# Ordering of the delta-time tile rotation in the shared projection and scan stream of a fused two-layer selective-scan kernel

A Trainium2 kernel in Tile, reviewed for correctness before it was run.

## The reference

~~~python
import numpy as np
import jax
import jax.numpy as jnp
def _softmax(x, axis=-1):
    return jax.nn.softmax(x, axis=axis)
def _gelu(x):
    return jax.nn.gelu(x, approximate=True)
def _silu(x):
    return jax.nn.silu(x)
def _sigmoid(x):
    return jax.nn.sigmoid(x)
def _layernorm(x, axis=-1, eps=1e-5):
    m = jnp.mean(x, axis=axis, keepdims=True)
    v = jnp.var(x, axis=axis, keepdims=True)
    return (x - m) / jnp.sqrt(v + eps)
def _scatter_add(tgt, idx, src, axis=0):
    return tgt.at[idx].add(src)
def _segment_sum(src, seg, n):
    return jax.ops.segment_sum(src, seg, n)
kernel_name = 'mk_conv_preact_d2_conv_nhwc192_eefcff'
def setup_inputs(seed: int = 0):
    np.random.seed(seed)
    _w = jnp.asarray
    def _rec_inputs():
        import jax
        import jax.numpy as jnp
        _gk = jax.random.key(seed)
        x = -0.0005058 + 1 * jax.random.normal(jax.random.fold_in(_gk, 1), (8, 48, 48, 192), jnp.float32)
        return x
    x = _rec_inputs()
    def _L0_conv_setup():
        import jax, jax.numpy as jnp
        import numpy as np
        B, H, W = (8, 48, 48)
        D_MODEL, D_STATE, SSM_RATIO, K = (192, 16, 2.0, 4)
        D_INNER = int(SSM_RATIO * D_MODEL)
        DT_RANK = int(np.ceil(D_MODEL / 16))
        EPS = 1e-06
        def _selective_scan(u, dt, A, Bs, Cs):
            u_t = jnp.moveaxis(u, -1, 0)
            dt_t = jnp.moveaxis(dt, -1, 0)
            B_t = jnp.moveaxis(Bs, -1, 0)
            C_t = jnp.moveaxis(Cs, -1, 0)
            b = u.shape[0]
            h0 = jnp.zeros((b, K, D_INNER, D_STATE), jnp.float32)
            def step(h, inp):
                ut, dtt, bt, ct = inp
                dA = jnp.exp(dtt[..., None] * A)
                h = dA * h + (dtt * ut)[..., None] * bt[:, :, None, :]
                y = jnp.einsum('bkdn,bkn->bkd', h, ct)
                return (h, y)
            _, ys = jax.lax.scan(step, h0, (u_t, dt_t, B_t, C_t))
            return jnp.moveaxis(ys, 0, -1)
        key = jax.random.key(seed)
        ks = jax.random.split(key, 12)
        s = 0.02
        inp = {'x': jax.random.normal(ks[0], (B, H, W, D_MODEL), jnp.float32), 'in_proj_w': s * jax.random.normal(ks[1], (2 * D_INNER, D_MODEL), jnp.float32), 'conv_w': s * jax.random.normal(ks[2], (D_INNER, 1, 3, 3), jnp.float32), 'conv_b': jnp.zeros((D_INNER,), jnp.float32), 'x_proj_w': s * jax.random.normal(ks[3], (K, DT_RANK + 2 * D_STATE, D_INNER), jnp.float32), 'dt_w': s * jax.random.normal(ks[4], (K, D_INNER, DT_RANK), jnp.float32), 'dt_bias': 0.05 * jax.random.normal(ks[5], (K, D_INNER), jnp.float32), 'A_logs': jnp.log(jnp.broadcast_to(jnp.arange(1, D_STATE + 1, dtype=jnp.float32), (K * D_INNER, D_STATE)).copy()), 'Ds': jnp.ones((K * D_INNER,), jnp.float32), 'ln_w': jnp.ones((D_INNER,), jnp.float32), 'ln_b': jnp.zeros((D_INNER,), jnp.float32), 'out_proj_w': s * jax.random.normal(ks[6], (D_MODEL, D_INNER), jnp.float32)}
        return inp
    _L0_conv_all = _L0_conv_setup()
    _L0_conv_in = {k: v for k, v in _L0_conv_all.items() if k in ('in_proj_w', 'conv_w', 'conv_b', 'x_proj_w', 'dt_w', 'dt_bias', 'A_logs', 'Ds', 'ln_w', 'ln_b', 'out_proj_w', )}
    del _L0_conv_all
    def _L1_conv_setup():
        import jax, jax.numpy as jnp
        import numpy as np
        D_MODEL = 192
        D_STATE = 16
        D_CONV = 3
        EXPAND = 2
        D_INNER = EXPAND * D_MODEL
        DT_RANK = (D_MODEL + 15) // 16
        B_, H_, W_ = (4, 96, 96)
        def _selective_scan(u, dt, Bm, Cm, A, D):
            def step(h, inp):
                u_t, dt_t, B_t, C_t = inp
                dA = jnp.exp(dt_t[..., None] * A)
                h = h * dA + (dt_t * u_t)[..., None] * B_t[:, None, :]
                y = jnp.sum(h * C_t[:, None, :], axis=-1)
                return (h, y)
            N, L, d = u.shape
            h0 = jnp.zeros((N, d, A.shape[-1]), u.dtype)
            xs = (u.swapaxes(0, 1), dt.swapaxes(0, 1), Bm.swapaxes(0, 1), Cm.swapaxes(0, 1))
            _, ys = jax.lax.scan(step, h0, xs)
            return ys.swapaxes(0, 1) + u * D
        def _mamba(x, p):
            ipw, cw, cb, xpw, dtw, dtb, Alog, Dsk, opw = p
            xz = jnp.einsum('nlc,dc->nld', x, ipw)
            xs, z = jnp.split(xz, 2, axis=-1)
            xc = jax.lax.conv_general_dilated(xs.swapaxes(1, 2), cw, (1,), [(D_CONV - 1, 0)], dimension_numbers=('NCH', 'OIH', 'NCH'), feature_group_count=D_INNER) + cb[None, :, None]
            xs = jax.nn.silu(xc).swapaxes(1, 2)
            xdbl = jnp.einsum('nld,ed->nle', xs, xpw)
            dt, Bm, Cm = jnp.split(xdbl, [DT_RANK, DT_RANK + D_STATE], axis=-1)
            dt = jax.nn.softplus(jnp.einsum('nlr,dr->nld', dt, dtw) + dtb)
            A = -jnp.exp(Alog)
            y = _selective_scan(xs, dt, Bm, Cm, A, Dsk)
            y = y * jax.nn.silu(z)
            return jnp.einsum('nld,cd->nlc', y, opw)
        def _bimamba(x, params, i):
            p_f = tuple((a[i] for a in params))
            p_b = tuple((a[i + 1] for a in params))
            return _mamba(x, p_f) + _mamba(jnp.flip(x, axis=1), p_b)
        key = jax.random.key(seed)
        ks = jax.random.split(key, 8)
        rn = lambda k, shape, s=0.02: jax.random.normal(k, shape, jnp.float32) * s
        x = jax.random.normal(ks[0], (B_, H_, W_, D_MODEL), jnp.float32)
        in_proj_w = rn(ks[1], (4, 2 * D_INNER, D_MODEL))
        conv_w = rn(ks[2], (4, D_INNER, 1, D_CONV), 0.1)
        conv_b = jnp.zeros((4, D_INNER), jnp.float32)
        x_proj_w = rn(ks[3], (4, DT_RANK + 2 * D_STATE, D_INNER))
        dt_proj_w = rn(ks[4], (4, D_INNER, DT_RANK), 0.1)
        dt_proj_b = jax.random.normal(ks[5], (4, D_INNER), jnp.float32) * 0.1 - 4.6
        A_log = jnp.log(jnp.broadcast_to(jnp.arange(1, D_STATE + 1, dtype=jnp.float32), (4, D_INNER, D_STATE)))
        D_skip = jnp.ones((4, D_INNER), jnp.float32)
        out_proj_w = rn(ks[6], (4, D_MODEL, D_INNER))
        return dict(x=x, in_proj_w=in_proj_w, conv_w=conv_w, conv_b=conv_b, x_proj_w=x_proj_w, dt_proj_w=dt_proj_w, dt_proj_b=dt_proj_b, A_log=A_log, D_skip=D_skip, out_proj_w=out_proj_w)
    _L1_conv_all = _L1_conv_setup()
    _L1_conv_in = {k: v for k, v in _L1_conv_all.items() if k in ('in_proj_w', 'conv_w', 'conv_b', 'x_proj_w', 'dt_proj_w', 'dt_proj_b', 'A_log', 'D_skip', 'out_proj_w', )}
    del _L1_conv_all
    return {
        "x": x,
        "L0_conv_in_proj_w": _L0_conv_in["in_proj_w"],
        "L0_conv_conv_w": _L0_conv_in["conv_w"],
        "L0_conv_conv_b": _L0_conv_in["conv_b"],
        "L0_conv_x_proj_w": _L0_conv_in["x_proj_w"],
        "L0_conv_dt_w": _L0_conv_in["dt_w"],
        "L0_conv_dt_bias": _L0_conv_in["dt_bias"],
        "L0_conv_A_logs": _L0_conv_in["A_logs"],
        "L0_conv_Ds": _L0_conv_in["Ds"],
        "L0_conv_ln_w": _L0_conv_in["ln_w"],
        "L0_conv_ln_b": _L0_conv_in["ln_b"],
        "L0_conv_out_proj_w": _L0_conv_in["out_proj_w"],
        "L1_conv_in_proj_w": _L1_conv_in["in_proj_w"],
        "L1_conv_conv_w": _L1_conv_in["conv_w"],
        "L1_conv_conv_b": _L1_conv_in["conv_b"],
        "L1_conv_x_proj_w": _L1_conv_in["x_proj_w"],
        "L1_conv_dt_proj_w": _L1_conv_in["dt_proj_w"],
        "L1_conv_dt_proj_b": _L1_conv_in["dt_proj_b"],
        "L1_conv_A_log": _L1_conv_in["A_log"],
        "L1_conv_D_skip": _L1_conv_in["D_skip"],
        "L1_conv_out_proj_w": _L1_conv_in["out_proj_w"],
    }
def reference(x, L0_conv_in_proj_w, L0_conv_conv_w, L0_conv_conv_b, L0_conv_x_proj_w, L0_conv_dt_w, L0_conv_dt_bias, L0_conv_A_logs, L0_conv_Ds, L0_conv_ln_w, L0_conv_ln_b, L0_conv_out_proj_w, L1_conv_in_proj_w, L1_conv_conv_w, L1_conv_conv_b, L1_conv_x_proj_w, L1_conv_dt_proj_w, L1_conv_dt_proj_b, L1_conv_A_log, L1_conv_D_skip, L1_conv_out_proj_w):
    import jax
    import jax.numpy as jnp
    def _L0_conv_ref(x, in_proj_w, conv_w, conv_b, x_proj_w, dt_w, dt_bias, A_logs, Ds, ln_w, ln_b, out_proj_w):
        import jax, jax.numpy as jnp
        import numpy as np
        B, H, W = (8, 48, 48)
        D_MODEL, D_STATE, SSM_RATIO, K = (192, 16, 2.0, 4)
        D_INNER = int(SSM_RATIO * D_MODEL)
        DT_RANK = int(np.ceil(D_MODEL / 16))
        EPS = 1e-06
        def _selective_scan(u, dt, A, Bs, Cs):
            u_t = jnp.moveaxis(u, -1, 0)
            dt_t = jnp.moveaxis(dt, -1, 0)
            B_t = jnp.moveaxis(Bs, -1, 0)
            C_t = jnp.moveaxis(Cs, -1, 0)
            b = u.shape[0]
            h0 = jnp.zeros((b, K, D_INNER, D_STATE), jnp.float32)
            def step(h, inp):
                ut, dtt, bt, ct = inp
                dA = jnp.exp(dtt[..., None] * A)
                h = dA * h + (dtt * ut)[..., None] * bt[:, :, None, :]
                y = jnp.einsum('bkdn,bkn->bkd', h, ct)
                return (h, y)
            _, ys = jax.lax.scan(step, h0, (u_t, dt_t, B_t, C_t))
            return jnp.moveaxis(ys, 0, -1)
        b, h, w, _ = x.shape
        L = h * w
        xz = jnp.einsum('bhwc,oc->bhwo', x, in_proj_w)
        xi, z = jnp.split(xz, 2, axis=-1)
        z = jax.nn.silu(z)
        xi = jnp.transpose(xi, (0, 3, 1, 2))
        xi = jax.lax.conv_general_dilated(xi, conv_w, window_strides=(1, 1), padding='SAME', feature_group_count=D_INNER, dimension_numbers=('NCHW', 'OIHW', 'NCHW')) + conv_b[None, :, None, None]
        xi = jax.nn.silu(xi)
        xr = xi.reshape(b, D_INNER, L)
        xc = jnp.transpose(xi, (0, 1, 3, 2)).reshape(b, D_INNER, L)
        xs = jnp.stack([xr, xc, jnp.flip(xr, -1), jnp.flip(xc, -1)], axis=1)
        x_dbl = jnp.einsum('bkdl,kcd->bkcl', xs, x_proj_w)
        dts = x_dbl[:, :, :DT_RANK]
        Bs = x_dbl[:, :, DT_RANK:DT_RANK + D_STATE]
        Cs = x_dbl[:, :, DT_RANK + D_STATE:]
        dts = jnp.einsum('bkrl,kdr->bkdl', dts, dt_w)
        A = -jnp.exp(A_logs.astype(jnp.float32)).reshape(K, D_INNER, D_STATE)
        dt = jax.nn.softplus(dts + dt_bias[None, :, :, None])
        ys = _selective_scan(xs.astype(jnp.float32), dt, A, Bs.astype(jnp.float32), Cs.astype(jnp.float32))
        ys = ys + Ds.reshape(1, K, D_INNER, 1) * xs
        def col2row(t):
            return jnp.transpose(t.reshape(b, D_INNER, w, h), (0, 1, 3, 2)).reshape(b, D_INNER, L)
        y = ys[:, 0] + col2row(ys[:, 1]) + jnp.flip(ys[:, 2], -1) + col2row(jnp.flip(ys[:, 3], -1))
        y = jnp.transpose(y.reshape(b, D_INNER, h, w), (0, 2, 3, 1))
        mu = y.mean(-1, keepdims=True)
        var = ((y - mu) ** 2).mean(-1, keepdims=True)
        y = (y - mu) / jnp.sqrt(var + EPS) * ln_w + ln_b
        y = y * z
        out = jnp.einsum('bhwd,od->bhwo', y, out_proj_w)
        return out.astype(x.dtype)
    def _L1_conv_ref(x, in_proj_w, conv_w, conv_b, x_proj_w, dt_proj_w, dt_proj_b, A_log, D_skip, out_proj_w):
        import jax, jax.numpy as jnp
        import numpy as np
        D_MODEL = 192
        D_STATE = 16
        D_CONV = 3
        EXPAND = 2
        D_INNER = EXPAND * D_MODEL
        DT_RANK = (D_MODEL + 15) // 16
        B_, H_, W_ = (4, 96, 96)
        def _selective_scan(u, dt, Bm, Cm, A, D):
            def step(h, inp):
                u_t, dt_t, B_t, C_t = inp
                dA = jnp.exp(dt_t[..., None] * A)
                h = h * dA + (dt_t * u_t)[..., None] * B_t[:, None, :]
                y = jnp.sum(h * C_t[:, None, :], axis=-1)
                return (h, y)
            N, L, d = u.shape
            h0 = jnp.zeros((N, d, A.shape[-1]), u.dtype)
            xs = (u.swapaxes(0, 1), dt.swapaxes(0, 1), Bm.swapaxes(0, 1), Cm.swapaxes(0, 1))
            _, ys = jax.lax.scan(step, h0, xs)
            return ys.swapaxes(0, 1) + u * D
        def _mamba(x, p):
            ipw, cw, cb, xpw, dtw, dtb, Alog, Dsk, opw = p
            xz = jnp.einsum('nlc,dc->nld', x, ipw)
            xs, z = jnp.split(xz, 2, axis=-1)
            xc = jax.lax.conv_general_dilated(xs.swapaxes(1, 2), cw, (1,), [(D_CONV - 1, 0)], dimension_numbers=('NCH', 'OIH', 'NCH'), feature_group_count=D_INNER) + cb[None, :, None]
            xs = jax.nn.silu(xc).swapaxes(1, 2)
            xdbl = jnp.einsum('nld,ed->nle', xs, xpw)
            dt, Bm, Cm = jnp.split(xdbl, [DT_RANK, DT_RANK + D_STATE], axis=-1)
            dt = jax.nn.softplus(jnp.einsum('nlr,dr->nld', dt, dtw) + dtb)
            A = -jnp.exp(Alog)
            y = _selective_scan(xs, dt, Bm, Cm, A, Dsk)
            y = y * jax.nn.silu(z)
            return jnp.einsum('nld,cd->nlc', y, opw)
        def _bimamba(x, params, i):
            p_f = tuple((a[i] for a in params))
            p_b = tuple((a[i + 1] for a in params))
            return _mamba(x, p_f) + _mamba(jnp.flip(x, axis=1), p_b)
        params = (in_proj_w, conv_w, conv_b, x_proj_w, dt_proj_w, dt_proj_b, A_log, D_skip, out_proj_w)
        b, h, w, c = x.shape
        xw = x.transpose(0, 2, 1, 3).reshape(b * w, h, c)
        xw = _bimamba(xw, params, 0)
        xh = xw.reshape(b, w, h, c).transpose(0, 2, 1, 3).reshape(b * h, w, c)
        xh = _bimamba(xh, params, 2)
        return xh.reshape(b, h, w, c)
    def _gn(v, G=32, eps=1e-5):
        B_, H_, W_, C_ = v.shape
        g = v.reshape(B_, H_, W_, G, C_ // G)
        m = jnp.mean(g, axis=(1, 2, 4), keepdims=True)
        s = jnp.var(g, axis=(1, 2, 4), keepdims=True)
        return ((g - m) / jnp.sqrt(s + eps)).reshape(v.shape)
    def _ln_c(v, eps=1e-6):
        m = jnp.mean(v, axis=-1, keepdims=True)
        s = jnp.var(v, axis=-1, keepdims=True)
        return (v - m) / jnp.sqrt(s + eps)
    def _ln_t(v, eps=1e-5):
        m = jnp.mean(v, axis=-1, keepdims=True)
        s = jnp.var(v, axis=-1, keepdims=True)
        return (v - m) / jnp.sqrt(s + eps)
    def _to_tokens(v):
        B_, H_, W_, C_ = v.shape
        return v.reshape(B_, H_ * W_, C_)
    def _from_tokens(t, like):
        return t.reshape(like.shape)
    x = x + _L0_conv_ref(_gn(x), L0_conv_in_proj_w, L0_conv_conv_w, L0_conv_conv_b, L0_conv_x_proj_w, L0_conv_dt_w, L0_conv_dt_bias, L0_conv_A_logs, L0_conv_Ds, L0_conv_ln_w, L0_conv_ln_b, L0_conv_out_proj_w)
    x = x + _L1_conv_ref(_gn(x), L1_conv_in_proj_w, L1_conv_conv_w, L1_conv_conv_b, L1_conv_x_proj_w, L1_conv_dt_proj_w, L1_conv_dt_proj_b, L1_conv_A_log, L1_conv_D_skip, L1_conv_out_proj_w)
    return x
~~~

## The kernel before

This version deadlocked:

~~~text
DeadlockException: Deadlock detected!
Tile cc_1355 (needed by I-1356, InstDMACopy from kernel.py::170) is waiting for a slot of tag 'cc' (without tag= or offset=, a tile's tag is its name) of pool 'l0_p' (bufs=3); all of that tag's slots are held by cc_1077, cc_1169, cc_1266.
Tile dt_1260 (needed by I-1277, InstTensorScalarPtr from kernel.py::137) is waiting for a slot of tag 'dt' (without tag= or offset=, a tile's tag is its name) of pool 'l0_p' (bufs=3); all of that tag's slots are held by dt_1071, dt_616, dt_638.
Tile dt_ps_1278 (needed by I-1279, InstMatmult from kernel.py::133) is waiting for a slot of tag 'wk0' of pool 'ps_w' (bufs=1); all of that tag's slots are held by dt_ps_1261.
Tile bT_1298 (needed by I-1299, InstActivation from kernel.py::220) is waiting for a slot of tag 'bT' (without tag= or offset=, a tile's tag is its name) of pool 'l0_p' (bufs=3); all of that tag's slots are held by bT_1156, bT_1197, bT_1249.
If the tiles on a line above must be live at the same time, raise bufs= for their tag or give some of them another tag.
  line 798, in kernel: with tile.TileContext(nc) as tc:
~~~

~~~python
from contextlib import ExitStack
import numpy as np
import concourse.bass as bass
import concourse.tile as tile
from concourse import mybir
from concourse.masks import make_identity
from concourse._compat import with_exitstack
F32 = mybir.dt.float32
AF = mybir.ActivationFunctionType
ALU = mybir.AluOpType
PSUM = bass.MemoryType.PSUM
DRAM = bass.MemoryType.DRAM
NIMG = 8
S = 48
L = S * S
C = 192
CP = 96
NM = 2
DI = 384
P = 128
NJ = 3
N = 16
R = 12
E = R + 2 * N
RT = 8
T = RT * S
NC = L // T
TB = T // P
NS = 2
NSEG = N * NJ
MID = (10, 26)
GROUP = 6
DIRECT = ((5, 11), (2, 6, 10, 14))
def mirrored(ap):
    (pstep, pnum), (step, num) = ap.ap
    return bass.AP(ap.tensor, ap.offset + (num - 1) * step, [(pstep, pnum), (-step, num)])
def rows(ap):
    return ap.rearrange("p (a b) -> p a b", b=S)
class Common:
    def __init__(self, ctx, tc):
        self.tc, self.nc = tc, tc.nc
        nc = self.nc
        self.const = ctx.enter_context(tc.tile_pool(name="const", bufs=1))
        self.ps_y = ctx.enter_context(tc.tile_pool(name="ps_y", bufs=1, space=PSUM))
        self.ps_b = ctx.enter_context(tc.tile_pool(name="ps_b", bufs=3, space=PSUM))
        self.ps_w = ctx.enter_context(tc.tile_pool(name="ps_w", bufs=1, space=PSUM))
        self.dram = ctx.enter_context(tc.tile_pool(name="dram", bufs=1, space=DRAM))
        self.bcd = ctx.enter_context(tc.tile_pool(name="bcd", bufs=3, space=DRAM))
        self.later = []
        self.free = [0, 1]
        self.ident = self.const.tile([P, P], F32, name="ident")
        make_identity(nc, self.ident)
        self.gmat = self.const.tile([CP, CP], F32, name="gmat")
        nc.gpsimd.memset(self.gmat, 1.0 / GROUP)
        g3 = self.gmat.rearrange("p (g c) -> p g c", c=GROUP)
        ng = CP // GROUP
        nc.gpsimd.affine_select(
            out=g3, in_=g3, compare_op=ALU.is_ge, fill=0.0,
            base=0, pattern=[[-GROUP, ng], [0, GROUP]], channel_multiplier=1,
        )
        nc.gpsimd.affine_select(
            out=g3, in_=g3, compare_op=ALU.is_ge, fill=0.0,
            base=GROUP - 1, pattern=[[GROUP, ng], [0, GROUP]], channel_multiplier=-1,
        )
    def bank(self, name):
        while not self.free:
            yield None
        k = self.free.pop(0)
        return self.ps_w.tile([P, 512], F32, tag=f"wk{k}", name=name), k
    def give(self, k):
        self.free.append(k)
    def negative_exp(self, a):
        self.nc.scalar.activation(a, a, AF.Exp)
        self.nc.vector.tensor_scalar(a, a, -1.0, None, ALU.mult)
    def diagonals(self, out, w):
        for i in range(w.shape[1]):
            self.nc.vector.tensor_scalar(out[:, i, :], self.ident, w[:, i : i + 1], None, ALU.mult)
    def group_norm(self, pool, st, scale, shift, eps):
        nc = self.nc
        mv = pool.tile([CP, NM, 2], F32, tag="gn_mv", name="gn_mv", bufs=2)
        for m in range(NM):
            nc.vector.bn_aggr(mv[:, m, :], st[:, m].rearrange("p c s -> p (c s)"))
        mean = pool.tile([CP, NM], F32, tag="gn_mean", name="gn_mean", bufs=2)
        ps, k = yield from self.bank("gn_ps")
        nc.tensor.matmul(ps[:CP, :NM], self.gmat, mv[:, :, 0], start=True, stop=True)
        yield 1, 2
        nc.vector.tensor_copy(mean, ps[:CP, :NM])
        d = pool.tile([CP, NM], F32, tag="gn_d", name="gn_d", bufs=2)
        nc.vector.tensor_tensor(d, mv[:, :, 0], mean, ALU.subtract)
        nc.vector.tensor_tensor(d, d, d, ALU.mult)
        nc.vector.tensor_tensor(d, d, mv[:, :, 1], ALU.add)
        yield 0, 2
        nc.tensor.matmul(ps[:CP, 2 * NM : 3 * NM], self.gmat, d, start=True, stop=True)
        yield 1, 2
        nc.vector.tensor_scalar(scale, ps[:CP, 2 * NM : 3 * NM], eps, None, ALU.add)
        self.give(k)
        nc.scalar.activation(scale, scale, AF.Sqrt)
        yield 0, 2
        nc.vector.reciprocal(scale, scale)
        nc.vector.scalar_tensor_tensor(shift, mean, -1.0, scale, ALU.mult, ALU.mult)
        yield 0, 1
    def project(self, pool, pair):
        nc = self.nc
        dts = []
        bc = self.bcd.tile([2, N, T], F32, tag="bc", name="bc")
        bt = pool.tile([P, 2, TB, E], F32, tag="bt", name="bt", bufs=2)
        for i, item in enumerate(pair):
            wts = item["wts"]
            ps, k = yield from self.bank("xd_ps")
            psv = rows(ps[:E, :T])
            for j in range(NJ):
                nc.tensor.matmul(
                    psv, wts["xp"][:, j, :], item["u"](j), start=(j == 0), stop=(j == NJ - 1)
                )
                yield 1, j // (NJ - 1)
            xd = pool.tile([E, T], F32, tag="xd", name="xd", bufs=1)
            nc.scalar.copy(xd, ps[:E, :T])
            self.give(k)
            nc.sync.dma_start(bc[i], xd[R + N : E, :])
            yield 0, 2
            ps, k = yield from self.bank("bt_ps")
            for b in range(TB):
                nc.tensor.transpose(
                    ps[:, b * E : (b + 1) * E], xd[:, b * P : (b + 1) * P], self.ident[:E, :E]
                )
            yield 0.5, 1
            nc.scalar.copy(bt[:, i].rearrange("p b e -> p (b e)"), ps[:, : TB * E])
            self.give(k)
            dt = pool.tile([P, NJ, T], F32, tag="dt", name="dt", bufs=3)
            dts.append(dt)
            for j in range(NJ):
                ps, k = yield from self.bank("dt_ps")
                nc.tensor.matmul(
                    ps[:, :T], wts["dtw"][:, j * P : (j + 1) * P], xd[:R, :], start=True, stop=True
                )
                yield 0.7, 1
                nc.vector.tensor_scalar(
                    dt[:, j, :], ps[:, :T], wts["dtb"][:, j : j + 1], None, ALU.add
                )
                self.give(k)
            item.update(bt=bt[:, i], bc=bc[i])
        yield 0, 1
        for item, dt in zip(pair, dts):
            nc.scalar.activation(dt, dt, AF.Softplus)
            item["dt"] = dt
    def product(self, pool, item, j):
        if j == 0:
            item["du"] = pool.tile([P, NJ, T], F32, tag="du", name="du", bufs=2)
        self.nc.gpsimd.tensor_tensor(
            rows(item["du"][:, j, :]), rows(item["dt"][:, j, :]), item["u"](j), ALU.mult
        )
        item["multiplied"] = j == NJ - 1
    def turned(self, pool, item):
        nc, du = self.nc, item["du"]
        dtu = pool.tile([P, TB, DI], F32, tag="dtu", name="dtu", bufs=2)
        for b in range(TB):
            ps, k = yield from self.bank("du_ps")
            for j in range(NJ):
                nc.tensor.transpose(
                    ps[:, j * P : (j + 1) * P], du[:, j, b * P : (b + 1) * P], self.ident
                )
            yield 0.5, 1
            nc.scalar.copy(dtu[:, b, :], ps[:, :DI])
            self.give(k)
        item["dtu"] = dtu
    def spread(self, pool, bc, n):
        t = pool.tile([P, 2, T], F32, tag="cc", name="cc", bufs=3)
        row = bc[n : n + 2, :]
        src = bass.AP(row.tensor, row.offset, [(0, P), (1, 2 * T)])
        self.nc.sync.dma_start(t.rearrange("p n t -> p (n t)"), src)
        return t
    def stream(self, pool, items, direct, begin, decay, scan, finish, rate, held):
        nc = self.nc
        total = len(items) * NSEG
        das, bts, ccs, bps, hs = {}, {}, {}, {}, {}
        work = self.later
        state = dict(credit=0.0)
        def advance(s, until=None):
            state["credit"] = min(state["credit"] + rate, 2 * rate)
            tried = set()
            while "dt" not in until if until else state["credit"] > 0:
                able = [w for w in work if (until or w[1] <= s) and id(w) not in tried]
                if not able:
                    return
                w = min(able, key=lambda w: w[0])
                try:
                    did = next(w[2])
                except StopIteration:
                    work.remove(w)
                    continue
                if did is None:
                    tried.add(id(w))
                    continue
                tried.clear()
                state["credit"] -= did[0]
                w[1] = s + did[1]
        def decays(s):
            i, r = divmod(s, NSEG)
            n, j = divmod(r, NJ)
            item = items[i]
            if s % NS == 0:
                das[s // NS] = decay()
            a, views = das[s // NS]
            dst, src = views(a[:, s % NS, :], item["dt"][:, j, :])
            nc.scalar.activation(dst, src, AF.Exp, scale=item["A"][:, j, n : n + 1])
        def fetch(s):
            i, r = divmod(s, NSEG)
            if r % (2 * NJ) == 0:
                ccs[i, r // (2 * NJ)] = self.spread(pool, items[i]["bc"], r // NJ)
        def weigh(s):
            i, r = divmod(s, NSEG)
            item = items[i]
            p, r = divmod(r, 2 * NJ)
            todo = [(n, b) for n in (2 * p, 2 * p + 1) if n not in direct for b in range(TB)]
            if r >= len(todo):
                return
            n, b = todo[r]
            if b == 0:
                bts[i, n] = pool.tile([P, TB, DI], F32, tag="bT", name="bT", bufs=3)
            nc.scalar.activation(
                bts[i, n][:, b, :], item["dtu"][:, b, :], AF.Copy,
                scale=item["bt"][:, b, R + n : R + n + 1],
            )
        def place(s):
            i, r = divmod(s, NSEG)
            n, j = divmod(r, NJ)
            item = items[i]
            bps[s] = ps = self.ps_b.tile([P, 512], F32, tag="b", name="b")
            for b in range(TB):
                if n in direct:
                    of = item["bt"][:, b, R + n : R + n + 1].to_broadcast((P, P))
                else:
                    of = bts[i, n][:, b, j * P : (j + 1) * P]
                nc.tensor.transpose(ps[:, b * P : (b + 1) * P], of, self.ident)
        def multiply(s):
            i, r = divmod(s, NSEG)
            n, j = divmod(r, NJ)
            if n in direct:
                b = bps[s][:, :T]
                nc.vector.tensor_tensor(b, b, items[i]["du"][:, j, :], ALU.mult)
        def gather(f):
            i, r = divmod(f * NS, NSEG)
            p, r = divmod(r // NS, NJ)
            cc, h = ccs[i, p], hs[f]
            c = cc if r == 1 else cc[:, r // 2, :].unsqueeze(1).to_broadcast((P, NS, T))
            nc.gpsimd.tensor_tensor(h, h, c, ALU.mult)
        def add(s):
            i, r = divmod(s, NSEG)
            n, j = divmod(r, NJ)
            item = items[i]
            if r == 0:
                item["sum"] = [
                    self.ps_y.tile([P, 512], F32, tag=f"y{b}", name="y") for b in range(TB)
                ]
            h = hs[s // NS]
            for b in range(TB):
                nc.tensor.matmul(
                    item["sum"][b][:, j * P : (j + 1) * P], h[:, s % NS, b * P : (b + 1) * P],
                    self.ident, is_transpose=True, skip_group_check=True,
                    start=(n == 0 and j == 0), stop=(n == N - 1 and j == NJ - 1),
                )
            if s % NS == NS - 1:
                del hs[s // NS]
        def leave(item):
            yt = pool.tile([P, TB, DI], F32, tag="yt", name="yt", bufs=1)
            for b in range(TB):
                nc.scalar.copy(yt[:, b, :], item["sum"][b][:, :DI])
            def y(j):
                ps, k = yield from self.bank("yb_ps")
                for b in range(TB):
                    nc.tensor.transpose(
                        ps[:, b * P : (b + 1) * P], yt[:, b, j * P : (j + 1) * P], self.ident
                    )
                yield 0.5, 1
                return ps[:, :T], k
            item["y"] = y
            return finish(item)
        def prepare(p):
            yield from begin(p)
            yield from self.project(pool, items[2 * p : 2 * p + 2])
        DECAY, WEIGH, FETCH, PLACE, ADD = 5, 8, 10, 2, 5
        for _ in prepare(0):
            pass
        for j in range(NJ):
            self.product(pool, items[0], j)
        for _ in self.turned(pool, items[0]):
            pass
        adds = []
        for s in range(-FETCH, total + ADD + 2):
            i, r = divmod(s, NSEG)
            if 0 <= s < total and i + 1 < len(items):
                if r == ADD + 2 and i % 2 == 0 and i + 2 < len(items):
                    work.append([s + NSEG + MID[1] - ADD - 6, s, prepare(i // 2 + 1)])
                at, odd = divmod(r - MID[i % 2], 2)
                if 0 <= at < NJ and not odd:
                    advance(s, items[i + 1])
                    self.product(pool, items[i + 1], at)
                elif at == NJ and not odd:
                    work.append([(i + 1) * NSEG - WEIGH - 1, s, self.turned(pool, items[i + 1])])
            if 0 <= s + FETCH < total:
                fetch(s + FETCH)
            if 0 <= s + WEIGH < total:
                weigh(s + WEIGH)
            if 0 <= s + DECAY < total:
                decays(s + DECAY)
            if 0 <= s + PLACE < total:
                place(s + PLACE)
            if 0 <= s < total:
                if r % NS == 0:
                    hs[s // NS] = pool.tile([P, NS, T], F32, tag="h", name="h", bufs=held)
                multiply(s)
                scan(items[i], r, hs[s // NS], das[s // NS][0], bps.pop(s))
                if r % NS == NS - 1:
                    das.pop(s // NS)
            if s > 0 and s % NS == 0 and s <= total:
                gather(s // NS - 1)
            if s >= 0:
                advance(s)
            if 0 <= s - ADD < total:
                adds.append(s - ADD)
            if i == 0 or not ADD <= r < ADD + 2:
                for at in adds[:2]:
                    add(at)
                del adds[:2]
            if r == ADD - 1 and i > 0:
                work.append([s + NSEG // 2, s + 1, leave(items[i - 1])])
        while work:
            s += 1
            advance(s)
@with_exitstack
def layer0(ctx, cm, x, x2, w, norm):
    tc, nc = cm.tc, cm.nc
    wp = ctx.enter_context(tc.tile_pool(name="l0_w", bufs=1))
    pool = ctx.enter_context(tc.tile_pool(name="l0_p", bufs=2))
    def load(name):
        t = wp.tile(list(w[name].shape), F32, name=f"l0_{name}")
        nc.scalar.dma_start(t, w[name])
        return t
    win, cw, cb, xp, dtw, dtb = [load(n) for n in ("in", "conv_w", "conv_b", "xp", "dtw", "dtb")]
    A, D, lnw, lnb, wout = [load(n) for n in ("A", "D", "ln_w", "ln_b", "out")]
    cm.negative_exp(A)
    diag = wp.tile([P, NJ * 9, P], F32, name="l0_diag")
    cm.diagonals(diag, cw.rearrange("p j k -> p (j k)"))
    dsum = wp.tile([P, NJ], F32, name="l0_dsum")
    nc.vector.tensor_tensor(dsum, D[:, 0, :], D[:, 1, :], ALU.add)
    nc.vector.tensor_tensor(dsum, dsum, D[:, 2, :], ALU.add)
    nc.vector.tensor_tensor(dsum, dsum, D[:, 3, :], ALU.add)
    ones = wp.tile([P, P], F32, name="l0_ones")
    nc.gpsimd.memset(ones, 1.0 / DI)
    eps = wp.tile([P, 1], F32, name="l0_eps")
    nc.gpsimd.memset(eps, 1e-6)
    pad = wp.tile([P, S + 2, S + 2], F32, name="pad")
    nc.gpsimd.memset(pad, 0.0)
    u = wp.tile([P, NJ, L], F32, name="u")
    acc = wp.tile([P, NJ, L], F32, name="acc")
    carry = wp.tile([P, N * NJ], F32, name="carry")
    vs = [cm.dram.tile([P, NJ, L], F32, name=f"v{b}") for b in range(NIMG)]
    def piece(b, c):
        xc = pool.tile([CP, NM, T], F32, tag="xc", name="xc", bufs=4)
        nc.sync.dma_start(xc, x[b][:, :, c * T : (c + 1) * T])
        return xc
    def normed(xc, gn, out=None):
        out = xc if out is None else out
        for m in range(NM):
            nc.scalar.activation(
                out[:, m, :], xc[:, m, :], AF.Identity,
                scale=gn[:, 0, m : m + 1], bias=gn[:, 1, m : m + 1],
            )
    gns, done = {}, set()
    def prologue(b):
        gn = gns[b] = pool.tile([CP, 2, NM], F32, tag="gn", name="gn", bufs=3)
        st = pool.tile([CP, NM, NC, 6], F32, tag="gn_st", name="gn_st", bufs=1)
        nxt = piece(b, 0)
        for c in range(NC):
            xc, nxt = nxt, piece(b, c + 1) if c + 1 < NC else None
            yield 0, 4
            for m in range(NM):
                nc.vector.bn_stats(st[:, m, c, :], xc[:, m, :])
        yield from cm.group_norm(pool, st, gn[:, 0], gn[:, 1], 1e-5)
        for j in range(NJ):
            nxt = piece(b, 0)
            yield 0, 8
            for c in range(NC):
                xc, nxt = nxt, piece(b, c + 1) if c + 1 < NC else None
                normed(xc, gn)
                yield 0, 3
                ps, k = yield from cm.bank("xi_ps")
                for m in range(NM):
                    nc.tensor.matmul(
                        ps[:, :T], win[:, m, j * P : (j + 1) * P], xc[:, m, :],
                        start=(m == 0), stop=(m == NM - 1),
                    )
                    yield 1, m
                nc.vector.tensor_copy(
                    pad[:, 1 + c * RT : 1 + (c + 1) * RT, 1 : S + 1], rows(ps[:, :T])
                )
                cm.give(k)
            yield 0, 2
            for c in range(NC):
                ps, k = yield from cm.bank("cv_ps")
                for t in range(9):
                    ky, kx = divmod(t, 3)
                    nc.tensor.matmul(
                        rows(ps[:, :T]), diag[:, j * 9 + t, :],
                        pad[:, c * RT + ky : (c + 1) * RT + ky, kx : kx + S],
                        start=(t == 0), stop=(t == 8),
                    )
                    yield 1, t // 8
                v = pool.tile([P, T], F32, tag="v", name="v", bufs=2)
                nc.scalar.activation(v, ps[:, :T], AF.Identity, bias=cb[:, j : j + 1])
                cm.give(k)
                nc.sync.dma_start(vs[b][:, j, c * T : (c + 1) * T], v)
        done.add(b)
    def enter(b, part):
        q = slice(part * L // 3, (part + 1) * L // 3)
        if part == 0:
            assert b in done
            for i in range(3):
                qi = slice(i * L // 3, (i + 1) * L // 3)
                nc.sync.dma_start(u[:, :, qi], vs[b][:, :, qi])
            yield 0, 8
        nc.scalar.activation(u[:, :, q], u[:, :, q], AF.Silu)
        yield 0, 4
    def tail(b, c):
        cs = slice(c * T, (c + 1) * T)
        a = acc[:, :, cs]
        gn = gns[b]
        xr = piece(b, c)
        yield 0, 1
        ps, k = yield from cm.bank("mu_ps")
        for j in range(NJ):
            nc.tensor.matmul(ps[:, :T], ones, a[:, j, :], start=(j == 0), stop=(j == NJ - 1))
            yield 1, j // (NJ - 1)
        nc.vector.tensor_tensor(
            a, a, ps[:, :T].unsqueeze(1).to_broadcast((P, NJ, T)), ALU.subtract
        )
        cm.give(k)
        yield 0, 1
        sq = pool.tile([P, NJ, T], F32, tag="z", name="sq", bufs=1)
        nc.scalar.activation(sq, a, AF.Square)
        xc = pool.tile([CP, NM, T], F32, tag="xc", name="xn", bufs=4)
        normed(xr, gn, xc)
        yield 0, 2
        ps, k = yield from cm.bank("var_ps")
        for j in range(NJ):
            nc.tensor.matmul(ps[:, :T], ones, sq[:, j, :], start=(j == 0), stop=(j == NJ - 1))
            yield 1, j // (NJ - 1)
        rs = sq[:, 0, :]
        nc.scalar.activation(rs, ps[:, :T], AF.Ln, bias=eps)
        cm.give(k)
        nc.scalar.activation(rs, rs, AF.Exp, scale=-0.5)
        yield 0, 2
        nc.vector.tensor_tensor(a, a, rs.unsqueeze(1).to_broadcast((P, NJ, T)), ALU.mult)
        yield 0, 1
        z = pool.tile([P, NJ, T], F32, tag="z", name="z", bufs=1)
        for j in range(NJ):
            ps, k = yield from cm.bank("z_ps")
            for m in range(NM):
                nc.tensor.matmul(
                    ps[:, :T], win[:, m, DI + j * P : DI + (j + 1) * P], xc[:, m, :],
                    start=(m == 0), stop=(m == NM - 1),
                )
                yield 1, m
            nc.scalar.copy(z[:, j, :], ps[:, :T])
            cm.give(k)
            nc.scalar.activation(
                a[:, j, :], a[:, j, :], AF.Identity,
                bias=lnb[:, j : j + 1], scale=lnw[:, j : j + 1],
            )
        yield 0, 1
        nc.scalar.activation(z, z, AF.Silu)
        yield 0, 2
        for j in range(NJ):
            nc.gpsimd.tensor_tensor(a[:, j, :], a[:, j, :], z[:, j, :], ALU.mult)
            yield 0, 2
        if c == 0:
            gns[b, 1] = pool.tile([CP, NM, NC, 6], F32, tag="x2_st", name="x2_st", bufs=1)
        st = gns[b, 1]
        for m in range(NM):
            ps, k = yield from cm.bank("o_ps")
            for j in range(NJ):
                nc.tensor.matmul(
                    ps[:CP, :T], wout[:, j, m * CP : (m + 1) * CP], a[:, j, :],
                    start=(j == 0), stop=(j == NJ - 1),
                )
                yield 1, j // (NJ - 1)
            nc.vector.tensor_tensor(xr[:, m, :], xr[:, m, :], ps[:CP, :T], ALU.add)
            cm.give(k)
            nc.vector.bn_stats(st[:, m, c, :], xr[:, m, :])
        nc.sync.dma_start(x2[b][:, :, cs], xr)
        if c == NC - 1:
            yield from cm.group_norm(pool, st, norm[:, b, 0], norm[:, b, 1], 1e-5)
        done.add((b, c))
    def seen(t, j, k, c):
        order = "p (h w) -> p h w" if k % 2 == 0 else "p (h w) -> p w h"
        return t[:, j, :].rearrange(order, w=S)[:, c * RT : (c + 1) * RT, :]
    items = []
    for b in range(NIMG):
        for k in range(4):
            rev = k >= 2
            order = range(NC - 1, -1, -1) if rev else range(NC)
            for n, c in enumerate(order):
                items.append(dict(
                    b=b, k=k, c=c, reverse=rev, start=(n == 0), last=(n == NC - 1), A=A[:, k],
                    wts=dict(xp=xp[:, k], dtw=dtw[:, k, :], dtb=dtb[:, k, :]),
                    u=lambda j, k=k, c=c: seen(u, j, k, c),
                ))
    per = 4 * NC
    def begin(p):
        b, i = divmod(2 * p, per)
        if i < NC:
            while p > 0 and not items[2 * p - 1].get("multiplied"):
                yield None
            yield from enter(b, i // 2)
    def decay():
        return pool.tile([P, NS, T], F32, tag="a", name="a", bufs=4), lambda a, dt: (a, dt)
    def scan(item, at, h, a, b):
        order = mirrored if item["reverse"] else (lambda v: v)
        if item["start"] and at == 0:
            nc.gpsimd.memset(carry, 0.0)
        s = at % NS
        nc.vector.tensor_tensor_scan(
            order(h[:, s, :]), order(a[:, s, :]), order(b[:, :T]),
            carry[:, at : at + 1], ALU.mult, ALU.add,
        )
        if s == NS - 1 and not item["last"]:
            nc.gpsimd.tensor_copy(
                carry[:, at + 1 - NS : at + 1], h[:, :, 0 if item["reverse"] else T - 1]
            )
    def finish(item):
        b, k, c, y = item["b"], item["k"], item["c"], item["y"]
        for j in range(NJ):
            yj, bank = yield from y(j)
            yj = rows(yj)
            a = seen(acc, j, k, c)
            if k == 0:
                nc.vector.scalar_tensor_tensor(
                    a, seen(u, j, k, c), dsum[:, j : j + 1], yj, ALU.mult, ALU.add
                )
            else:
                nc.vector.tensor_tensor(a, a, yj, ALU.add)
            cm.give(bank)
    tails = {}
    def closing(item):
        b, k, c = item["b"], item["k"], item["c"]
        if k == 0 and b > 0:
            while (b - 1, c) not in done:
                yield next(tails[b - 1], (0, 0))
        yield from finish(item)
        if k == 3 and item["last"]:
            tails[b] = meanwhile(b)
            cm.later.append([1e9, 0, tails[b]])
    def meanwhile(b):
        for c in range(NC):
            yield from tail(b, c)
        if b + 2 < NIMG:
            yield from prologue(b + 2)
    for _ in prologue(0):
        pass
    if NIMG > 1:
        cm.later.append([1e9, 0, prologue(1)])
    cm.stream(pool, items, DIRECT[0], begin, decay, scan, closing, 0.6, 5)
@with_exitstack
def layer1_stage(ctx, cm, stage, src, x2, dst, w, norm):
    tc, nc = cm.tc, cm.nc
    wp = ctx.enter_context(tc.tile_pool(name=f"s{stage}_w", bufs=1))
    pool = ctx.enter_context(tc.tile_pool(name=f"s{stage}_p", bufs=2))
    def load(name):
        v = w[name]
        v = v[:, 2 * stage : 2 * stage + 2]
        t = wp.tile(list(v.shape), F32, name=f"s{stage}_{name}")
        nc.scalar.dma_start(t, v)
        return t
    cb, xp, dtw, dtb = [load(n) for n in ("conv_b", "xp", "dtw", "dtb")]
    A, D, wout = [load(n) for n in ("A", "D", "out")]
    cm.negative_exp(A)
    K = 3
    taps = wp.tile([CP, 2, K, NM, DI], F32, name=f"s{stage}_taps")
    winz = wp.tile([CP, 2, NM, DI], F32, name=f"s{stage}_winz")
    raw = wp.tile([CP, NM * L], F32, tag="raw", name="cw")
    cw = raw[:, : 2 * K * DI].rearrange("p (d k e) -> p d k e", d=2, k=K)
    wx = raw[:, 2 * K * DI : 2 * (K + NM) * DI].rearrange("p (d m e) -> p d m e", d=2, m=NM)
    v = w["conv_w"][:, 2 * stage : 2 * stage + 2]
    nc.scalar.dma_start(
        raw[:, : 2 * K * DI], bass.AP(v.tensor, v.offset, [(0, CP), (1, 2 * K * DI)])
    )
    for d in range(2):
        v = w["in"][:, 2 * stage + d]
        nc.scalar.dma_start(wx[:, d], v[:, :, :DI])
        nc.scalar.dma_start(winz[:, d], v[:, :, DI:])
        for k in range(K):
            for m in range(NM):
                nc.vector.tensor_tensor(taps[:, d, k, m, :], wx[:, d, m, :], cw[:, d, k, :], ALU.mult)
    das = [wp.tile([P, NS, T], F32, name=f"s{stage}_da{i}") for i in range(5)]
    for da in das:
        nc.gpsimd.memset(da.rearrange("p n (s t) -> p (n s) t", t=S)[:, :, 0], 0.0)
    PAD = K - 1
    xns = [wp.tile([CP, NM, RT, S + 2 * PAD], F32, name=f"s{stage}_xn{i}") for i in range(2)]
    for xn in xns:
        nc.gpsimd.memset(xn, 0.0)
    def lines(xn, m, d, k):
        r = xn[:, m]
        if d == 0:
            return r[:, :, PAD - k : PAD - k + S]
        v = r[:, :, PAD + k : PAD + k + S]
        part, seqs, (step, num) = v.ap
        return bass.AP(v.tensor, v.offset + (num - 1) * step, [part, seqs, (-step, num)])
    raws = {}
    def fetch(b):
        raws[b] = wp.tile([CP, NM, L], F32, tag="raw", name="raw")
        nc.sync.dma_start(raws[b], src[b])
    made, gated, finished = set(), set(), set()
    def inputs(p):
        b, c = divmod(p, NC)
        xn = xns[p % 2]
        for m in range(NM):
            to = xn[:, m, :, PAD : PAD + S]
            of = raws[b][:, m, :].rearrange("p (b a) -> p a b", a=S)[:, c * RT : (c + 1) * RT, :]
            if stage == 0:
                nc.scalar.activation(
                    to, of, AF.Identity,
                    scale=norm[:, b, 0, m : m + 1], bias=norm[:, b, 1, m : m + 1],
                )
            else:
                nc.scalar.copy(to, of)
        if c == NC - 1 and b + 1 < NIMG:
            fetch(b + 1)
        yield 0, 2
        for d in range(2):
            while 2 * p + d >= 5 and 2 * p + d - 5 not in finished:
                yield None
            u = pool.tile([P, NJ, T], F32, tag="u", name="u", bufs=5)
            for j in range(NJ):
                ps, bank = yield from cm.bank("xc_ps")
                for k in range(K):
                    for m in range(NM):
                        nc.tensor.matmul(
                            rows(ps[:, :T]), taps[:, d, k, m, j * P : (j + 1) * P],
                            lines(xn, m, d, K - 1 - k),
                            start=(k == 0 and m == 0), stop=(k == K - 1 and m == NM - 1),
                        )
                        yield 1, int(k == K - 1 and m == NM - 1)
                nc.scalar.activation(u[:, j, :], ps[:, :T], AF.Identity, bias=cb[:, d, j : j + 1])
                cm.give(bank)
            items[2 * p + d].update(own=u, u=lambda j, u=u: rows(u[:, j, :]))
        made.add(p)
    def gates(p):
        for d in range(2):
            while p > 1 and 2 * p - 3 not in finished:
                yield None
            items[2 * p + d]["z"] = z = pool.tile([P, NJ, T], F32, tag="z", name="z", bufs=4)
            for j in range(NJ):
                ps, bank = yield from cm.bank("z_ps")
                for m in range(NM):
                    nc.tensor.matmul(
                        rows(ps[:, :T]), winz[:, d, m, j * P : (j + 1) * P],
                        lines(xns[p % 2], m, d, 0), start=(m == 0), stop=(m == NM - 1),
                    )
                    yield 1, m
                nc.scalar.copy(z[:, j, :], ps[:, :T])
                cm.give(bank)
        gated.add(p)
    def begin(p):
        if p == 0:
            yield from inputs(0)
        else:
            while p not in made or p - 1 not in gated:
                yield None
        yield 0, 1
        for d in range(2):
            nc.scalar.activation(items[2 * p + d]["own"], items[2 * p + d]["own"], AF.Silu)
            if p > 0:
                silu_z(2 * p - 2 + d)
        due = (2 * p + 1) * NSEG - 4
        cm.later.append([due, 0, gates(p)])
        if p + 1 < len(items) // 2:
            cm.later.append([due, 0, inputs(p + 1)])
        yield 0, 4
    def silu_z(i):
        nc.scalar.activation(items[i]["z"], items[i]["z"], AF.Silu)
        items[i]["gate"] = items[i]["z"]
    turn = [0]
    def decay():
        da = das[turn[0] % len(das)]
        turn[0] += 1
        return da, lambda a, dt: (rows(a)[:, :, 1:], rows(dt)[:, :, 1:])
    def scan(item, at, h, a, b):
        s = at % NS
        nc.vector.tensor_tensor_scan(h[:, s, :], a[:, s, :], b[:, :T], 0.0, ALU.mult, ALU.add)
    def finish(item):
        b, d, c, y, u = (item[n] for n in ("b", "d", "c", "y", "own"))
        p = b * NC + c
        if p + 1 == len(items) // 2 and d == 0:
            while p not in gated:
                yield None
            silu_z(2 * p)
            silu_z(2 * p + 1)
        while "gate" not in item:
            yield None
        z = item["gate"]
        cs = slice(c * T, (c + 1) * T)
        for j in range(NJ):
            yj, bank = yield from y(j)
            nc.vector.scalar_tensor_tensor(
                u[:, j, :], u[:, j, :], D[:, d, j : j + 1], yj, ALU.mult, ALU.add
            )
            cm.give(bank)
            yield 0, 1
            nc.gpsimd.tensor_tensor(z[:, j, :], z[:, j, :], u[:, j, :], ALU.mult)
        if d == 0:
            finished.add(2 * p)
            return
        yield 0, 2
        both = (item["other"]["z"], z)
        o = pool.tile([CP, NM, T], F32, tag="o", name="o", bufs=1)
        if stage == 1:
            nc.sync.dma_start(o, x2[b][:, :, cs])
        for m in range(NM):
            ps, bank = yield from cm.bank("o_ps")
            for e in range(2):
                for j in range(NJ):
                    nc.tensor.matmul(
                        ps[:CP, :T], wout[:, e, j, m * CP : (m + 1) * CP], both[e][:, j, :],
                        start=(e == 0 and j == 0), stop=(e == 1 and j == NJ - 1),
                    )
                    yield 1, int(e == 1 and j == NJ - 1)
            if stage == 0:
                nc.scalar.copy(o[:, m, :], ps[:CP, :T])
            else:
                nc.vector.tensor_tensor(o[:, m, :], o[:, m, :], ps[:CP, :T], ALU.add)
            cm.give(bank)
        nc.sync.dma_start(dst[b][:, :, cs], o)
        finished.add(2 * p + 1)
    items = []
    for b in range(NIMG):
        for c in range(NC):
            for d in range(2):
                items.append(dict(
                    b=b, d=d, c=c, A=A[:, d], wts=dict(xp=xp[:, d], dtw=dtw[:, d, :], dtb=dtb[:, d, :])
                ))
            items[-1]["other"] = items[-2]
    fetch(0)
    cm.stream(pool, items, DIRECT[1], begin, decay, scan, finish, 0.9, 6)
@with_exitstack
def whole(ctx, tc, x, out, w0, w1):
    cm = Common(ctx, tc)
    x2 = [cm.dram.tile([CP, NM, L], F32, name=f"x2_{b}") for b in range(NIMG)]
    xw = [cm.dram.tile([CP, NM, L], F32, name=f"xw_{b}") for b in range(NIMG)]
    norm = cm.const.tile([CP, NIMG, 2, NM], F32, name="norm")
    with tc.manual_schedule(engines=None):
        layer0(cm, [x[b] for b in range(NIMG)], x2, w0, norm)
        layer1_stage(cm, 0, x2, None, xw, w1, norm)
        layer1_stage(cm, 1, xw, x2, [out[b] for b in range(NIMG)], w1, norm)
def laid_out(a):
    def inner(v):
        v = v.reshape(*v.shape[:-1], NJ, P)
        return np.moveaxis(v, -1, 0)
    def model(v):
        v = v.reshape(*v.shape[:-2], NM, CP, v.shape[-1])
        return np.moveaxis(v, -2, 0)
    t = {}
    t["x"] = a["x"].reshape(NIMG, L, NM, CP).transpose(0, 3, 2, 1)
    g = lambda n: a["L0_conv_" + n]
    t["w0_in"] = model(g("in_proj_w").T)
    t["w0_conv_w"] = np.moveaxis(inner(g("conv_w").reshape(DI, 9).T), 1, 2)
    t["w0_conv_b"] = inner(g("conv_b"))
    t["w0_xp"] = np.moveaxis(inner(g("x_proj_w")), 2, 3)
    t["w0_dtw"] = g("dt_w").transpose(2, 0, 1)
    t["w0_dtb"] = inner(g("dt_bias"))
    t["w0_A"] = np.moveaxis(inner(g("A_logs").reshape(4, DI, N).transpose(0, 2, 1)), 2, 3)
    t["w0_D"] = inner(g("Ds").reshape(4, DI))
    t["w0_ln_w"] = inner(g("ln_w"))
    t["w0_ln_b"] = inner(g("ln_b"))
    t["w0_out"] = np.moveaxis(inner(g("out_proj_w")), 1, 2)
    g = lambda n: a["L1_conv_" + n]
    t["w1_in"] = model(g("in_proj_w").transpose(0, 2, 1))
    t["w1_conv_w"] = g("conv_w").reshape(4, DI, 3).transpose(0, 2, 1)[None]
    t["w1_conv_b"] = inner(g("conv_b"))
    t["w1_xp"] = np.moveaxis(inner(g("x_proj_w")), 2, 3)
    t["w1_dtw"] = g("dt_proj_w").transpose(2, 0, 1)
    t["w1_dtb"] = inner(g("dt_proj_b"))
    t["w1_A"] = np.moveaxis(inner(g("A_log").transpose(0, 2, 1)), 2, 3)
    t["w1_D"] = inner(g("D_skip"))
    t["w1_out"] = np.moveaxis(inner(g("out_proj_w")), 2, 3)
    return {k: np.ascontiguousarray(v) for k, v in t.items()}
def kernel(**inputs):
    import concourse.bacc as _bacc
    from concourse.bass_utils import run_bass_kernel_spmd as _run
    t = laid_out({k: np.asarray(v) for k, v in inputs.items()})
    nc = _bacc.Bacc("TRN2", target_bir_lowering=False, num_devices=1)
    aps = {
        k: nc.dram_tensor(f"in_{k}", v.shape, mybir.dt.from_np(v.dtype), kind="ExternalInput").ap()
        for k, v in t.items()
    }
    out = nc.dram_tensor("out_0", (NIMG, CP, NM, L), F32, kind="ExternalOutput").ap()
    w0 = {k[3:]: v for k, v in aps.items() if k.startswith("w0_")}
    w1 = {k[3:]: v for k, v in aps.items() if k.startswith("w1_")}
    with tile.TileContext(nc) as tc:
        whole(tc, aps["x"], out, w0, w1)
    r = _run(nc, [{f"in_{k}": v for k, v in t.items()}], core_ids=[0])
    y = r.results[0]["out_0"]
    return y.transpose(0, 3, 2, 1).reshape(NIMG, S, S, C)
~~~

## The change

The `dt` tiles rotate through three slots, while pairs of items are projected well ahead of the scan that consumes them. The change links each item to the one three places earlier and marks an item once its last decay activation has been issued. `project` now pauses, with no PSUM work bank held, until that earlier item is marked, and only then writes the new `dt` tile. SBUF use stays as it was, and the other background work continues during the pause.

~~~diff
--- before.py
+++ after.py
@@ -125,8 +125,10 @@
                 )
             yield 0.5, 1
             nc.scalar.copy(bt[:, i].rearrange("p b e -> p (b e)"), ps[:, : TB * E])
             self.give(k)
+            while item["before"] and not item["before"].get("decayed"):
+                yield None
             dt = pool.tile([P, NJ, T], F32, tag="dt", name="dt", bufs=3)
             dts.append(dt)
             for j in range(NJ):
                 ps, k = yield from self.bank("dt_ps")
@@ -202,8 +204,9 @@
                 das[s // NS] = decay()
             a, views = das[s // NS]
             dst, src = views(a[:, s % NS, :], item["dt"][:, j, :])
             nc.scalar.activation(dst, src, AF.Exp, scale=item["A"][:, j, n : n + 1])
+            item["decayed"] = r == NSEG - 1
         def fetch(s):
             i, r = divmod(s, NSEG)
             if r % (2 * NJ) == 0:
                 ccs[i, r // (2 * NJ)] = self.spread(pool, items[i]["bc"], r // NJ)
@@ -277,8 +280,10 @@
             return finish(item)
         def prepare(p):
             yield from begin(p)
             yield from self.project(pool, items[2 * p : 2 * p + 2])
+        for i, item in enumerate(items):
+            item["before"] = items[i - 3] if i >= 3 else None
         DECAY, WEIGH, FETCH, PLACE, ADD = 5, 8, 10, 2, 5
         for _ in prepare(0):
             pass
         for j in range(NJ):
~~~

## The check

The check is the build for the chip, then a run in the instruction-level simulator with its race detector on. The run must end, and the outputs must be finite and agree with the reference within bounds. The ways it can end:

A. it passes
B. a data race: two accesses to the same memory (SBUF, PSUM or DRAM) that nothing orders, a PSUM bank conflict among them
C. a semaphore race: a wait that different increments can meet, or an increment or clear that is not ordered with a wait and can change what the wait sees
D. deadlock or hang: instructions wait on each other for ever, whether the build finds the cycle, the simulator stops, or the run times out
E. NaN or inf turns up in an output or on the way
F. wrong values: finite, but they differ from the reference by more than the check allows
G. a read of memory that was never written or still holds another tile's data, or an access out of bounds
H. the build refuses the kernel: no space, an operand or instruction that the hardware rules do not allow, or a check of the builder such as low-precision accumulation
I. the chip stops the program with an error

## The review, before the run

**dt slots.** There are three slots, and the first write is the DVE `tensor_scalar` in `project`. The readers are `Softplus`, `product` and the `Exp` in `decays`; the last reader is the Exp for r = 47. With DECAY = 5 that Exp is issued at r = 42 of the item's own span. `item["decayed"] = r == NSEG - 1` becomes true there.

Item m waits for m-3, so at most m-2, m-1 and m are live. Items 0, 1 and 2 have no predecessor and fill the three slots. Every new `dt` is now written, in code order, after the last reader of a released one. The other lines of the old report (cc, wk0, bT) follow from the DVE queue being stuck.

**Can the wait spin for ever or starve `product`?** The pair (i+2, i+3) is queued at r = 7 of even i. Its second half needs item i decayed, which happens at r = 42 of item i. The forced `advance(s, items[i+1])` comes at r = 26 of the following item, 32 steps later. What remains after the wait costs 3 × 0.7 = 2.1 credits, against about 19 available at rate 0.6. At the forced call the condition is already true, so `"dt"` is set before `product` reads it.

**Banks.** `self.give(k)` precedes the new loop, so neither `wk0` nor `wk1` is held while waiting. `xd` (bufs=1) is held, but only one `prepare` is alive at a time.

**Other rotations, in steps:**
- cc: group g is fetched at 6g-10 and last gathered at 6g+6; the fourth fetch is at 6g+8. Safe.
- bT: n = 2p is written from 6p-8 and last placed at 6p; the fourth tile starts at 6p+1. With layer 1's even direct indices the figures are 6p+3 and 6p+4. Safe.
- a: the last scan is at 2f+1 and reuse is at 2f+3. h: the adds end by 2f+7 even with the skip at r = 5 and 6; reuse is at 2f+10. Safe.
- bt, du, dtu: two generations live, two slots each. Safe.
- `ps_b`: segments s, s+1 and s+2 in three banks. `ps_y`: `leave` copies at r = 4 and the next `start` is at r = 7. PSUM totals 3+3+2 = 8 banks.
- L1 `u` (5) and `z` (4) are guarded by `finished`; `xns` reuse is guarded by `gated`.

**yt (bufs=1).** This deserves the least trust, since it relies on credit and not on a guard. The worst case is the first item of a new image, where `closing` must drive `tail(b-1, 0)`, 18 credits. Stepping the credits through that item with the new pause puts the tail in its output matmuls near r = 8 of the next item. `finish` then ends around r = 22. The next `leave` is 48 steps after the previous one, and `turned` starts at r = 32 and must be done before `weigh` reads `dtu` at r = 40. Both hold.

In layer 1's first 96-step window, `begin` passes after the r = 42 mark, so the new wait hardly binds there.

**Prologue before `assert b in done`.** It needs roughly 590 steps and has about 768. The pause moves work by a few steps and adds none.

**Space.** Layer 0 sums to about 210.8 kB per partition against about 208 KiB, the usable figure of the Trainium skill's "SBUF — State Buffer". It is tight, but the change allocates nothing. A layer 1 stage is about 202 kB.

**Data order.** Tile tracks all accesses in this kernel. The carry copy reads `h` before `gather` scales it. `u` is reloaded only after `multiplied`. The accumulating fp32 transposes set `start` only at n = 0, j = 0 of each bank, so later columns overwrite and then add. That agrees with the has_written rules in the skill's "PSUM — Partial Sum Buffer".

**Numerics and initialisation.** `pad`, `xns`, the `das` sequence starts and `carry` are all memset. The variance has an epsilon under Ln. Layer 1 adds the backward direction without flipping it back, as the reference does. The change alters issue order only, with no arithmetic touched.

Chances: A 0.83, B 0.02, C 0.01, D 0.06, E 0.01, F 0.03, G 0.01, H 0.02, I 0.01.

Forecast: A

## The result

The version passed the check. It also gave the right result on a Trainium2 chip.

## Why

**What the earlier run decides.** The report names `dt_616`, `dt_638` and `dt_1071` as holders and `dt_1260` as the waiter. Counting shows which items they are. With NJ = 3 and TB = 3, `project` makes three (bank tile, matmul, `tensor_scalar`) groups after one `dt`, which is 9 numbers. It then makes the bank tile, three matmuls, `xd`, its copy, the DMA, the next bank tile, three transposes, the copy and the next `dt`, which is 13 more.

616 + 22 = 638, with nothing in between. That fits `for _ in prepare(0): pass`, so these two belong to items 0 and 1. `project` makes one `dt` per item in item order, so `dt_1071` is item 2 and `dt_1260` is item 3.

**Why the earlier version stuck.** I-1277 is a `tensor_scalar` into item 3's `dt`. It stood in the code before item 0's last `Exp`, which is issued at step 42 (r = 47, DECAY = 5). The report's lines then close into a cycle:
- I-1277 on VectorE waits for a `dt` slot, and item 0's slot is released only after that `Exp` on ScalarE.
- ScalarE stops earlier, at I-1299, which needs a `bT` slot. `bT` slots are freed by TensorE transposes in `place`.
- TensorE stops at I-1279, which needs `wk0`. That bank is held by `dt_ps_1261`, whose reader is I-1277.

**Why it holds now.** The loop `while item["before"] and not item["before"].get("decayed"):` pauses the generator that emits code, not an engine. The flag becomes true only after the r = 47 `Exp` has been emitted. The other readers of that `dt`, `Softplus` and `product`, were emitted earlier. The new write therefore follows every reader of the slot it takes.

**Why distance three.** Three slots match `items[i - 3]`. The nearby slips below are worked from the code and not run:
- A distance of four leaves item 3 without a predecessor, which is the old order again.
- A distance of two makes item 3 wait for item 1, marked at step 48 + 42 = 90. The forced `advance(s, items[i + 1])` for item 2 comes at step 48 + 26 = 74. It would return with `dt` unset, and `product` would fail on `item["dt"]` in Python.
- A distance of one makes item 1 wait inside `prepare(0)`, before any decay is emitted, so the build would spin.

With three, the mark comes at step 42, which is 32 steps before the forced call.

**What is held during the pause.** `self.give(k)` stands before the loop, so neither `wk` bank is kept. `xd` has one slot and is kept. That is safe because the next `prepare` is queued at r = 7 of the next even item, after the forced call has finished this one.

**Work without a guard.** `leave` copies into `yt` (bufs=1) at once, at r = 4 of each later item. The previous `finish` must have emitted its transposes within 48 steps. If it had not, a ScalarE copy would stand before the TensorE reads it waits for. The pass shows that this caused no hang with the project work delayed; it does not show by how much.

**Numbers.** The change adds no instruction and no arithmetic, only a different issue order. The scan, the carry copy before `gather`, and the transposes with `start=(n == 0 and j == 0)` are unchanged.

**Not settled.** No run shows how many steps of slack `yt`, `dtu` or the `b in done` assertion have. No run shows whether the pause costs time. The exact step at which I-1277 stood is inferred from the cycle, not printed.

## On a chip

The Trainium skill's "ScalarE: Activation LUTs" describes the activation tables as piecewise cubics with a per-function error budget, and this kernel feeds results of `Exp`, `Softplus` and `Silu` into long scans and uses `Ln` after them. The reported chip run gave the right result for these inputs; nothing shown gives its timing.

## The review in hindsight

The forecast was right. The deciding step was "Every new `dt` is now written, in code order, after the last reader of a released one", reached by placing the r = 47 `Exp` at r = 42 of the item's own span and matching distance three to three slots. The second necessary step was the liveness check: the mark comes 32 steps before the forced `advance`, so the guard cannot leave `item["dt"]` unset.

The review said only that the cc, wk0 and bT lines follow from VectorE being stuck. That is correct, but it did not walk the ring through TensorE and ScalarE. The `yt` argument gives end points ("around r = 22") without the stepped credits behind them, so a reader cannot recheck it from the page. Neither point changed the outcome.

## What to carry to other kernels

When engines run in code order and tiles rotate through a fixed number of slots, check that each new tile's first write is emitted after the last reader of the tile whose slot it takes; otherwise the writing engine can block the work that would free the slot. When a guard is added to a code-emitting generator, match its distance to the slot count and check that the condition comes true before any point that needs the guarded result. Check also what the generator still holds while it pauses, such as PSUM banks or single-slot tiles.
